# A change to a kernel

A Trainium2 kernel in raw Bass. Each change is traced through the code before it is run; then its result is given, and at the end why.

## The inputs

From the reference program:

~~~python
kernel_name = 'mk_adj_preln_d1_adj_r2_6f2ef9'
~~~

The reference program's inputs, by name, type and shape:

~~~text
x: float32 [16, 512, 384]
adj: float32 [16, 512, 512]
L0_gnn_Wl: float32 [2, 384, 384]
L0_gnn_bl: float32 [2, 384]
L0_gnn_Ws: float32 [2, 384, 384]
L0_gnn_bs: float32 [2, 384]
L0_gnn_Wr: float32 [2, 384, 384]
L0_gnn_br: float32 [2, 384]
L0_gnn_ln_w: float32 [2, 384]
L0_gnn_ln_b: float32 [2, 384]
~~~

## The kernel

This version passes the check below. Lines that stand in the diff are not repeated here, as marked.

~~~python
from contextlib import ExitStack
import concourse.bass as bass
from concourse import mybir
F32 = mybir.dt.float32
F32R = mybir.dt.float32r
ALU = mybir.AluOpType
ACT = mybir.ActivationFunctionType
P = 128
def build_digcn(nc, x, adj, wl_t, bl, ws_t, bs, wr_t, br, ln_w, ln_b, out):
    n_graphs, n_rows, dim = x.shape
    layers = wl_t.shape[0]
    pairs = n_graphs // 2
    TILES = n_rows // P
    KB = dim // P
# ... lines 15 to 30 stand in the diff
    FREED0 = CREDIT + KB
    off_at = [0, 3 * P, 5 * P]
    ctx = ExitStack()
    with ctx:
        def sb(name, shape, dt=F32):
            return ctx.enter_context(nc.sbuf_tensor(name, shape, dt))
        def sem(name):
            return ctx.enter_context(nc.semaphore(name))
# ... lines 39 to 45 stand in the diff
        bias = sb("bias", [P, layers, 3, dim])
        gamma = sb("gamma", [P, layers, dim])
        beta = sb("beta", [P, layers, dim])
        x_sb = [sb(f"x_{g}", [P, TILES, dim]) for g in "ab"]
        adj_sb = [sb(f"adj_{g}", [P, TILES, n_rows]) for g in "ab"]
        h = sb("h", [P, TILES, dim])
        ht_hi = sb("ht_hi", [P, 2, KB, n_rows], F32R)
        ht_lo = sb("ht_lo", [P, 2, KB, n_rows], F32R)
        u_off = sb("u_off", [P, 6 * P])
        e_sb = sb("e_sb", [P, TILES, n_rows])
        proj = sb("proj", [P, 2, 2 * dim])
        hw_hi = sb("hw_hi", [P, TILES, 2 * dim], F32R)
        hw_lo = sb("hw_lo", [P, TILES, 2 * dim], F32R)
        hs = sb("hs", [P, TILES, dim])
        et_hi = sb("et_hi", [P, 2, n_rows], F32R)
        et_lo = sb("et_lo", [P, 2, n_rows], F32R)
        dg = sb("dg", [P, 2, 2, 2, P], F32R)
        z = sb("z", [P, TILES, dim])
        diag_junk = sb("diag_junk", [P, TILES, P])
        neg_max = sb("neg_max", [P, TILES])
        z_sum = sb("z_sum", [P, TILES])
        e_sum = sb("e_sum", [P, TILES])
        e_diag = sb("e_diag", [P, TILES])
# ... lines 69 to 87 stand in the diff
        u_raw = sem("u_raw")
        u_full = sem("u_full")
        unit_ready = sem("unit_ready")
        off_copied = sem("off_copied")
        exp_done = sem("exp_done")
        hw_hi_done = sem("hw_hi_done")
        hw_lo_done = sem("hw_lo_done")
# ... lines 95 to 101 stand in the diff
        recip_done = sem("recip_done")
        bank_freed = sem("bank_freed")
        stats_done = sem("stats_done")
        aggr_done = sem("aggr_done")
# ... lines 106 to 116 stand in the diff
        consts = sem("consts")
        vec_loaded = sem("vec_loaded")
        w_loaded = [sem("w_loaded_even"), sem("w_loaded_odd")]
        w_hi_done = sem("w_hi_done")
        w_lo0_done = sem("w_lo0_done")
        w_lo1_done = sem("w_lo1_done")
        XS = 2 * TILES + 1
        def bank(s, unit):
            return rot_ps[(UNITS * s + unit) % ROT]
        def value(per_step, it, s, count):
            return it * (STEPS * per_step) + (per_step * s + count)
        def ready(it, s, unit):
            return value(UNITS, it, s, KB + unit + 1)
        def freed(it, s, unit):
            return value(UNITS, it, s, FREED0 + unit + 1)
        def all_pairs(eng, body):
            if pairs > 1:
                with eng.Fori(0, pairs - 1) as it:
                    body(it, False)
            body(pairs - 1, True)
        def rows(dram, graph):
            return dram[graph].rearrange("(t p) n -> p t n", p=P)
        w_parts = [wl_t, wr_t, ws_t]
        chunks = [(layer, kb) for layer in range(layers) for kb in range(KB)]
        z_flat = z[:, :, :].rearrange("p t n -> p (t n)")
        w_stages = [w_stage[:, :], z_flat[:, 0:3 * dim]]
        block = ctx.enter_context(nc.Block())
        @block.sync
        def _(sp):
            def load_w(c):
                layer, kb = chunks[c]
                for n, part in enumerate(w_parts):
                    sp.dma_start(w_stages[c % 2][:, n * dim:(n + 1) * dim],
                                 part[layer, kb * P:(kb + 1) * P, :]).then_inc(w_loaded[c % 2], 16)
            sp.dma_start(x_sb[0][:, :, :], rows(x, 0)).then_inc(x_loaded[0], 16)
            load_w(0)
            load_w(1)
            sp.dma_start(adj_sb[0][:, :, :], rows(adj, 0)).then_inc(adj_loaded[0], 16)
            for tile, vec in ((bias[:, :, 0, :], bl), (bias[:, :, 1, :], br), (bias[:, :, 2, :], bs),
                              (gamma[:, :, :], ln_w), (beta[:, :, :], ln_b)):
                sp.dma_start(tile, vec.partition_broadcast(P)).then_inc(vec_loaded, 16)
            sp.dma_start(x_sb[1][:, :, :], rows(x, 1)).then_inc(x_loaded[1], 16)
            for c in range(2, len(chunks)):
                if c - 2 < KB:
                    sp.wait_ge(w_lo0_done, c - 1)
                else:
                    sp.wait_ge(w_lo1_done, c - 1 - KB)
                load_w(c)
            sp.dma_start(adj_sb[1][:, :, :], rows(adj, 1)).then_inc(adj_loaded[1], 16)
            def pair(it, last):
                for g in range(2):
                    s = 2 + g
                    if not last:
                        sp.wait_ge(masked, value(TILES, it, s, TILES))
                        sp.dma_start(adj_sb[g][:, :, :], rows(adj, it * 2 + (2 + g))).then_inc(adj_loaded[g], 16)
                    sp.wait_ge(final_done, it * (2 * TILES) + TILES * (g + 1))
                    sp.dma_start(rows(out, it * 2 + g), z[:, :, :]).then_inc(out_stored, 16)
                    if not last:
                        sp.dma_start(x_sb[g][:, :, :], rows(x, it * 2 + (2 + g))).then_inc(x_loaded[g], 16)
            all_pairs(sp, pair)
            sp.wait_ge(out_stored, 16 * (n_graphs + 1))
        @block.tensor
        def _(pe):
            def products(dst, pairs_of_operands, first=True, last=True):
                n = len(pairs_of_operands)
                for m, (a_hi, a_lo, b_hi, b_lo) in enumerate(pairs_of_operands):
                    pe.matmul(dst, a_hi, b_hi, start=first and m == 0, stop=False)
# ... lines 184 to 194 stand in the diff
                for t in range(TILES):
                    done = pe.transpose(rot_ps[(db - KB) % ROT][:, t * P:(t + 1) * P],
                                        h[:, t, db * P:(db + 1) * P], ident[:, :])
# ... lines 198 to 215 stand in the diff
                             [(a_t[0][:, kb, lo:hi], a_t[1][:, kb, lo:hi],
                               a_t[0][:, kb, lo:n_rows], a_t[1][:, kb, lo:n_rows])
                              for kb in range(KB)]).then_inc(u_raw, 1)
                if s == 0:
                    pe.wait_ge(w_lo0_done, KB)
                if s == 2:
                    pe.wait_ge(w_lo1_done, KB)
                project(0, 0)
                project(0, 1)
                for t in range(1, TILES):
                    pe.wait_ge(off_copied, value(3, it, s, min(t + 1, 3)))
                    for above in range(t):
                        at = off_at[above] + (t - above - 1) * P
# ... lines 229 to 271 stand in the diff
            def split_ht(parity, banks):
                for db, (src, count, _) in enumerate(banks):
                    act.wait_ge(unit_ready, count)
                    act.activation(ht_hi[:, parity, db, :], src, ACT.Copy).then_inc(ht_hi_done, 1)
            x_norm(1, 0)
            split_ht(0, [(rot_ps[(db - KB) % ROT][:, :], db + 1, None) for db in range(KB)])
            for c, (layer, kb) in enumerate(chunks):
# ... lines 279 to 286 stand in the diff
                    act.activation(u_off[:, off_at[t]:off_at[t] + width], u_ps[t][:, (t + 1) * P:n_rows],
                                   ACT.Copy).then_inc(off_copied, 1)
                def exp(t):
# ... lines 290 to 304 stand in the diff
                        act.activation(h[:, t, :], z[:, t, :], ACT.Relu).then_inc(h_done, 1)
                elif s == 0:
# ... lines 307 to 326 stand in the diff
            def x_statistics(g):
                for t in range(TILES):
                    dve.bn_stats(x_stats[:, t, :], x_sb[g][:, t, :]).then_inc(x_stats_done, 1)
            def x_variance(count):
                for t in range(TILES):
# ... lines 332 to 337 stand in the diff
                for db, (src, count) in enumerate(banks):
                    dve.wait_ge(ht_hi_done, count)
                    low_part(ht_lo[:, parity, db, :], src, ht_hi[:, parity, db, :])
            dve.memset(diag_junk[:, :, :], 0.0).then_inc(bank_freed, CREDIT)
            dve.wait_ge(x_loaded[0], 16)
# ... lines 343 to 348 stand in the diff
                dve.tensor_tensor(w_lo[:, 0, c, :], w_stages[c % 2], w_hi[:, 0, c, :].bitcast(F32),
                                  ALU.subtract).then_inc(w_lo0_done, 1)
            dve.wait_ge(consts, 6)
# ... lines 352 to 358 stand in the diff
                        dve.wait_ge(off_copied, value(3, it, s, 1))
                    else:
                        dve.wait_ge(u_full, value(3, it, s, t))
                    dve.tensor_scalar(e_sb[:, t, :], u_ps[t][:, :], -scale, None, ALU.mult, ALU.min,
                                      accum_out=neg_max[:, t:t + 1]).then_inc(max_done, 1)
                def mask(t):
                    if t == 0:
                        dve.wait_ge(adj_loaded[g], it * 16 + 16)
                    dve.wait_ge(exp_done, value(TILES, it, s, t + 1))
                    dve.scalar_tensor_tensor(out=e_sb[:, t, :], in0=e_sb[:, t, :], scalar=1.0,
# ... lines 369 to 382 stand in the diff
                    dve.scalar_tensor_tensor(out=diag_junk[:, t, :], in0=e_sb[:, t, t * P:(t + 1) * P],
# ... lines 384 to 392 stand in the diff
                mask(1)
                project(1, 0)
                mask(2)
# ... lines 396 to 450 stand in the diff
                        dve.scalar_tensor_tensor(out=z[:, t, :], in0=z[:, t, :], scalar=0.0,
                                                 in1=x_sb[g][:, t, :], op0=ALU.max,
                                                 op1=ALU.add).then_inc(final_done, 1)
            all_pairs(dve, lambda it, last: [step(it, s, last) for s in range(STEPS)])
        @block.gpsimd
        def _(pool):
            pool.memset(ident[:, :], 0.0).then_inc(consts, 1)
            pool.memset(tri[:, :, :], 1.0).then_inc(consts, 1)
            pool.memset(minus_half[:, :], -0.5).then_inc(consts, 1)
            pool.wait_ge(consts, 3)
            pool.affine_select(out=ident[:, :], in_=ident[:, :], compare_op=ALU.not_equal, fill=1.0,
                               base=0, pattern=[[-1, P]], channel_multiplier=1).then_inc(consts, 1)
            pool.affine_select(out=tri[:, 0, :], in_=tri[:, 0, :], compare_op=ALU.is_gt, fill=0.0,
# ... lines 464 to 518 stand in the diff
    import concourse.bacc as bacc
    from concourse.bass_utils import run_bass_kernel_spmd
    nc = bacc.Bacc("TRN2", target_bir_lowering=False, num_devices=1)
    data = {
        "x": x, "adj": adj,
        "wl_t": np.transpose(L0_gnn_Wl, (0, 2, 1)), "bl": L0_gnn_bl,
        "ws_t": np.transpose(L0_gnn_Ws, (0, 2, 1)), "bs": L0_gnn_bs,
        "wr_t": np.transpose(L0_gnn_Wr, (0, 2, 1)), "br": L0_gnn_br,
        "ln_w": L0_gnn_ln_w, "ln_b": L0_gnn_ln_b,
    }
    arrays, args = {}, {}
    for name, value in data.items():
        a = np.ascontiguousarray(value)
        arrays[f"{name}_dram"] = a
        args[name] = nc.dram_tensor(f"{name}_dram", a.shape, mybir.dt.from_np(a.dtype), kind="ExternalInput").ap()
    args["out"] = nc.dram_tensor("out_dram", x.shape, F32, kind="ExternalOutput").ap()
    build_digcn(nc, **args)
    result = run_bass_kernel_spmd(nc, [arrays], core_ids=[0])
    return result.results[0]["out_dram"]
~~~

## The check

Each version is built for the chip and then run in the instruction-level simulator with its race detector on. The run must end, and the outputs must be finite and agree with the reference within bounds. A version can fail by a data race, a semaphore race, a deadlock, NaN or inf, wrong values, a read of memory that it has not written, or a refusal by the build. The simulator fills memory that was never written with NaN and refuses most reads of bytes that still belong to an earlier tile.

## Change 1, to the kernel above

~~~diff
--- before.py
+++ after.py
@@ -15,16 +15,11 @@
     scale = 1.0 / float(dim) ** 0.5
     STEPS = 2 * layers
     assert (TILES, layers) == (4, 2)
-    def unit_p(t, proj):
-        return 3 * t + proj
-    def unit_t(db):
-        return 3 * TILES + db
-    C_ORDER = [("E", 0), ("E", 1), ("C", 0), ("E", 2), ("C", 1), ("E", 3), ("C", 2), ("C", 3)]
-    def unit_e(i, t_units):
-        return 3 * TILES + t_units + C_ORDER.index(("E", i))
-    def unit_c(i, t_units):
-        return 3 * TILES + t_units + C_ORDER.index(("C", i))
-    UNITS = 3 * TILES + KB + len(C_ORDER)
+    ORDER = ([("P", t, n) for t in range(TILES) for n in range(3)][:-1]
+             + [("E", 0), ("P", TILES - 1, 2), ("E", 1)] + [("T", db) for db in range(KB)]
+             + [("C", 0), ("E", 2), ("C", 1), ("E", 3), ("C", 2), ("C", 3)])
+    ORDER_LAST = [u for u in ORDER if u[0] != "T"]
+    UNITS = len(ORDER)
     ROT = 4
     assert (UNITS * STEPS) % ROT == 0
     CREDIT = 8
@@ -39,7 +34,6 @@
         ident = sb("ident", [P, P])
         tri = sb("tri", [P, 2, P])
         minus_half = sb("minus_half", [P, TILES])
-        minus_one = sb("minus_one", [P, TILES])
         w_hi = sb("w_hi", [P, layers, KB, 3 * dim], F32R)
         w_lo = sb("w_lo", [P, layers, KB, 3 * dim], F32R)
         w_stage = sb("w_stage", [P, 3 * dim])
@@ -69,19 +63,15 @@
         den = sb("den", [P, TILES])
         recip = sb("recip", [P, TILES])
         recip_sq = sb("recip_sq", [P, TILES])
-        neg_recip = sb("neg_recip", [P, TILES])
         stats = sb("stats", [P, TILES, 6])
         mv = sb("mv", [P, TILES, 2])
         var_eps = sb("var_eps", [P, TILES])
         rstd = sb("rstd", [P, TILES])
         ln_scale = sb("ln_scale", [P, TILES])
-        neg_scale = sb("neg_scale", [P, TILES])
-        ln_shift = sb("ln_shift", [P, TILES])
         x_stats = sb("x_stats", [P, TILES, 6])
         x_mv = sb("x_mv", [P, TILES, 2])
         x_var_eps = sb("x_var_eps", [P, TILES])
         x_rstd = sb("x_rstd", [P, TILES])
-        x_neg_rstd = sb("x_neg_rstd", [P, TILES])
         x_shift = sb("x_shift", [P, TILES])
         u_ps = [ctx.enter_context(nc.psum_tensor(f"u_ps{t}", [P, n_rows], F32)) for t in range(TILES)]
         rot_ps = [ctx.enter_context(nc.psum_tensor(f"rot_ps{t}", [P, n_rows], F32)) for t in range(ROT)]
@@ -95,7 +85,6 @@
         h_done = sem("h_done")
         ht_hi_done = sem("ht_hi_done")
         et_hi_done = sem("et_hi_done")
-        z_done = sem("z_done")
         max_done = sem("max_done")
         masked = sem("masked")
         diag_done = sem("diag_done")
@@ -106,11 +95,13 @@
         var_done = sem("var_done")
         final_done = sem("final_done")
         dg_done = sem("dg_done")
-        coef_chain = sem("coef_chain")
-        gamma_done = sem("gamma_done")
+        centred = sem("centred")
+        scale_done = sem("scale_done")
         affine_done = sem("affine_done")
+        rstd_done = sem("rstd_done")
+        x_rstd_done = sem("x_rstd_done")
+        x_shift_done = sem("x_shift_done")
         x_stats_done = sem("x_stats_done")
-        x_chain = sem("x_chain")
         x_loaded = [sem(f"x_loaded_{g}") for g in "ab"]
         adj_loaded = [sem(f"adj_loaded_{g}") for g in "ab"]
         out_stored = sem("out_stored")
@@ -184,11 +175,6 @@
                     pe.matmul(dst, a_hi, b_lo, start=False, stop=False)
                     done = pe.matmul(dst, a_lo, b_hi, start=False, stop=last and m == n - 1)
                 return done
-            def transpose_h(s, db):
-                for t in range(TILES):
-                    done = pe.transpose(bank(s, unit_t(db))[:, t * P:(t + 1) * P],
-                                        h[:, t, db * P:(db + 1) * P], ident[:, :])
-                done.then_inc(unit_ready, 1)
             pe.wait_ge(consts, 6)
             pe.wait_ge(h_done, TILES)
             for db in range(KB):
@@ -198,18 +184,46 @@
                 done.then_inc(unit_ready, 1)
             pe.wait_ge(bank_freed, FREED0)
             def step(it, s, last):
-                t_units = 0 if last and s == STEPS - 1 else KB
+                order = ORDER_LAST if last and s == STEPS - 1 else ORDER
+                def unit(*what):
+                    return order.index(what)
                 cur, layer = s % 2, s // 2
                 a_t = [ht_hi[:, cur], ht_lo[:, cur]]
                 def project(t, n):
-                    pe.wait_ge(bank_freed, freed(it, s, unit_p(t, n) - ROT))
+                    pe.wait_ge(bank_freed, freed(it, s, unit("P", t, n) - ROT))
                     lo, hi = t * P, (t + 1) * P
                     cols = slice(n * dim, (n + 1) * dim)
-                    products(bank(s, unit_p(t, n))[:, 0:dim],
+                    products(bank(s, unit("P", t, n))[:, 0:dim],
                              [(a_t[0][:, kb, lo:hi], a_t[1][:, kb, lo:hi],
                                w_hi[:, layer, kb, cols], w_lo[:, layer, kb, cols])
                               for kb in range(KB)]).then_inc(unit_ready, 1)
-                pe.wait_ge(bank_freed, value(UNITS, it, s, FREED0 + unit_t(KB - 1) + 1 - UNITS))
+                def transpose_h(db):
+                    pe.wait_ge(bank_freed, freed(it, s, unit("T", db) - ROT))
+                    for t in range(TILES):
+                        done = pe.transpose(bank(s, unit("T", db))[:, t * P:(t + 1) * P],
+                                            h[:, t, db * P:(db + 1) * P], ident[:, :])
+                    done.then_inc(unit_ready, 1)
+                def transpose_e(i):
+                    pe.wait_ge(masked, value(TILES, it, s, i + 1))
+                    pe.wait_ge(bank_freed, freed(it, s, unit("E", i) - ROT))
+                    for j in range(TILES):
+                        done = pe.transpose(bank(s, unit("E", i))[:, j * P:(j + 1) * P],
+                                            e_sb[:, i, j * P:(j + 1) * P], ident[:, :])
+                    done.then_inc(unit_ready, 1)
+                def attend(i):
+                    pe.wait_ge(bank_freed, freed(it, s, unit("E", i)))
+                    dst = bank(s, unit("C", i))[:, 0:dim]
+                    for m, j in enumerate(j for j in range(TILES) if j != i):
+                        if i == 0:
+                            pe.wait_ge(hw_lo_done, value(TILES, it, s, j + 1))
+                        cols = slice((j < i) * dim, ((j < i) + 1) * dim)
+                        products(dst, [(et_hi[:, i % 2, j * P:(j + 1) * P], et_lo[:, i % 2, j * P:(j + 1) * P],
+                                        hw_hi[:, j, cols], hw_lo[:, j, cols])], first=m == 0, last=False)
+                    pe.wait_ge(dg_done, value(2 * TILES, it, s, 2 * (i + 1)))
+                    products(dst, [(dg[:, i % 2, 0, n, :], dg[:, i % 2, 1, n, :],
+                                    hw_hi[:, i, n * dim:(n + 1) * dim], hw_lo[:, i, n * dim:(n + 1) * dim])
+                                   for n in range(2)], first=False).then_inc(unit_ready, 1)
+                pe.wait_ge(bank_freed, value(UNITS, it, s, FREED0 + ORDER.index(("T", KB - 1)) + 1 - UNITS))
                 for t in range(TILES):
                     lo, hi = t * P, (t + 1) * P
                     products(u_ps[t][:, lo:n_rows],
@@ -229,43 +243,22 @@
                         done = pe.transpose(u_ps[t][:, above * P:(above + 1) * P],
                                             u_off[:, at:at + P], ident[:, :])
                     done.then_inc(u_full, 1)
-                for t in range(TILES):
-                    for n in range(3):
-                        if (t, n) not in ((0, 0), (0, 1)):
-                            project(t, n)
-                if t_units:
-                    pe.wait_ge(h_done, value(TILES, it, s, 2 * TILES))
-                    for db in range(KB):
-                        pe.wait_ge(bank_freed, freed(it, s, unit_t(db) - ROT))
-                        transpose_h(s, db)
-                for kind, i in C_ORDER:
-                    if kind == "E":
-                        pe.wait_ge(masked, value(TILES, it, s, i + 1))
-                        pe.wait_ge(bank_freed, freed(it, s, unit_e(i, t_units) - ROT))
-                        for j in range(TILES):
-                            done = pe.transpose(bank(s, unit_e(i, t_units))[:, j * P:(j + 1) * P],
-                                                e_sb[:, i, j * P:(j + 1) * P], ident[:, :])
-                        done.then_inc(unit_ready, 1)
-                        continue
-                    if i == 0:
-                        pe.wait_ge(hw_lo_done, value(TILES, it, s, TILES))
-                    pe.wait_ge(bank_freed, freed(it, s, unit_e(i, t_units)))
-                    dst = bank(s, unit_c(i, t_units))[:, 0:dim]
-                    off_diagonal = [(et_hi[:, i % 2, j * P:(j + 1) * P], et_lo[:, i % 2, j * P:(j + 1) * P],
-                                     hw_hi[:, j, (j < i) * dim:((j < i) + 1) * dim],
-                                     hw_lo[:, j, (j < i) * dim:((j < i) + 1) * dim])
-                                    for j in range(TILES) if j != i]
-                    products(dst, off_diagonal, last=False)
-                    pe.wait_ge(dg_done, value(2 * TILES, it, s, 2 * (i + 1)))
-                    diagonal = [(dg[:, i % 2, 0, n, :], dg[:, i % 2, 1, n, :],
-                                 hw_hi[:, i, n * dim:(n + 1) * dim], hw_lo[:, i, n * dim:(n + 1) * dim])
-                                for n in range(2)]
-                    products(dst, diagonal, first=False).then_inc(unit_ready, 1)
+                for what in order[2:]:
+                    if what[0] == "P":
+                        project(*what[1:])
+                    elif what[0] == "T":
+                        if what[1] == 0:
+                            pe.wait_ge(h_done, value(TILES, it, s, 2 * TILES))
+                        transpose_h(what[1])
+                    elif what[0] == "E":
+                        transpose_e(what[1])
+                    else:
+                        attend(what[1])
             all_pairs(pe, lambda it, last: [step(it, s, last) for s in range(STEPS)])
         @block.scalar
         def _(act):
             def x_norm(count, g):
-                act.wait_ge(x_chain, count * 3)
+                act.wait_ge(x_shift_done, count)
                 for t in range(TILES):
                     act.activation(h[:, t, :], x_sb[g][:, t, :], ACT.Relu, bias=x_shift[:, t:t + 1],
                                    scale=x_rstd[:, t:t + 1]).then_inc(h_done, 1)
@@ -279,8 +272,9 @@
                 act.wait_ge(w_loaded[c % 2], 48 * (c // 2 + 1))
                 act.activation(w_hi[:, layer, kb, :], w_stages[c % 2], ACT.Copy).then_inc(w_hi_done, 1)
             def step(it, s, last):
-                t_units = 0 if last and s == STEPS - 1 else KB
-                layer = s // 2
+                order = ORDER_LAST if last and s == STEPS - 1 else ORDER
+                def unit(*what):
+                    return order.index(what)
                 def copy_off(t):
                     act.wait_ge(u_raw, value(TILES, it, s, t + 1))
                     width = (TILES - 1 - t) * P
@@ -290,15 +284,18 @@
                     act.wait_ge(max_done, value(TILES, it, s, t + 1))
                     act.activation(e_sb[:, t, :], u_ps[t][:, :], ACT.Exp, bias=neg_max[:, t:t + 1],
                                    scale=scale, accum_out=z_sum[:, t:t + 1]).then_inc(exp_done, 1)
-                copy_off(0)
-                copy_off(1)
-                exp(0)
-                copy_off(2)
-                for t in range(1, TILES):
+                for t in range(TILES - 1):
+                    copy_off(t)
+                for t in range(TILES):
                     exp(t)
-                for t in range(TILES):
-                    act.wait_ge(bank_freed, freed(it, s, unit_p(t, 1)))
+                def split_proj(t):
+                    act.wait_ge(bank_freed, freed(it, s, unit("P", t, 1)))
                     act.activation(hw_hi[:, t, :], proj[:, t % 2, :], ACT.Copy).then_inc(hw_hi_done, 1)
+                def split_e(i):
+                    act.wait_ge(unit_ready, ready(it, s, unit("E", i)))
+                    act.activation(et_hi[:, i % 2, :], bank(s, unit("E", i))[:, :], ACT.Copy).then_inc(et_hi_done, 1)
+                for t in range(TILES - 1):
+                    split_proj(t)
                 if s in (1, 2):
                     for t in range(TILES):
                         act.wait_ge(affine_done, value(TILES, it, s, t + 1 - TILES))
@@ -307,20 +304,14 @@
                     x_norm(it * 2 + 2, 1)
                 elif not last:
                     x_norm(it * 2 + 3, 0)
-                if t_units:
-                    split_ht(1 - s % 2, [(bank(s, unit_t(db))[:, :], ready(it, s, unit_t(db)), None)
+                split_proj(TILES - 1)
+                split_e(0)
+                split_e(1)
+                if order is ORDER:
+                    split_ht(1 - s % 2, [(bank(s, unit("T", db))[:, :], ready(it, s, unit("T", db)), None)
                                          for db in range(KB)])
-                for i in range(TILES):
-                    act.wait_ge(unit_ready, ready(it, s, unit_e(i, t_units)))
-                    act.activation(et_hi[:, i % 2, :], bank(s, unit_e(i, t_units))[:, :], ACT.Copy).then_inc(et_hi_done, 1)
-                if s in (0, 3):
-                    act.wait_ge(out_stored, it * 32 + 16 * (1 + (s == 3)))
-                else:
-                    act.wait_ge(h_done, value(TILES, it, s, 2 * TILES))
-                act.wait_ge(coef_chain, value(4, it, s, 4))
-                for t in range(TILES):
-                    act.activation(z[:, t, :], hs[:, t, :], ACT.Identity, bias=ln_shift[:, t:t + 1],
-                                   scale=ln_scale[:, t:t + 1]).then_inc(z_done, 1)
+                split_e(2)
+                split_e(3)
             all_pairs(act, lambda it, last: [step(it, s, last) for s in range(STEPS)])
         @block.vector
         def _(dve):
@@ -332,6 +323,10 @@
                     dve.bn_aggr(x_mv[:, t, :], x_stats[:, t, :]).then_inc(x_stats_done, 1)
                 dve.wait_ge(x_stats_done, (count - 1) * XS + 2 * TILES)
                 dve.tensor_scalar(x_var_eps[:, :], x_mv[:, :, 1], 1e-5, None, ALU.add).then_inc(x_stats_done, 1)
+            def x_coefficients(count):
+                dve.wait_ge(x_rstd_done, count)
+                dve.scalar_tensor_tensor(out=x_shift[:, :], in0=x_mv[:, :, 0], scalar=-1.0, in1=x_rstd[:, :],
+                                         op0=ALU.mult, op1=ALU.mult).then_inc(x_shift_done, 1)
             def low_part(dst, src, hi):
                 dve.tensor_tensor(dst, src, hi.bitcast(F32), ALU.subtract).then_inc(bank_freed, 1)
             def split_ht(parity, banks):
@@ -343,6 +338,7 @@
             x_statistics(0)
             dve.wait_ge(x_stats_done, TILES)
             x_variance(1)
+            x_coefficients(1)
             split_ht(0, [(rot_ps[(db - KB) % ROT][:, :], db + 1) for db in range(KB)])
             for c in range(KB):
                 dve.wait_ge(w_hi_done, c + 1)
@@ -352,7 +348,9 @@
             dve.wait_ge(vec_loaded, 5 * 16)
             dve.wait_ge(bank_freed, CREDIT)
             def step(it, s, last):
-                t_units = 0 if last and s == STEPS - 1 else KB
+                order = ORDER_LAST if last and s == STEPS - 1 else ORDER
+                def unit(*what):
+                    return order.index(what)
                 g, layer = s % 2, s // 2
                 def row_max(t):
                     if t == 0:
@@ -369,14 +367,14 @@
                                              in1=adj_sb[g][:, t, :], op0=ALU.mult, op1=ALU.mult,
                                              accum_out=e_sum[:, t:t + 1]).then_inc(masked, 1)
                 def project(t, n):
-                    dve.wait_ge(unit_ready, ready(it, s, unit_p(t, n)))
+                    dve.wait_ge(unit_ready, ready(it, s, unit("P", t, n)))
                     if n == 2:
                         dst = hs[:, t, :]
                     else:
                         if n == 0 and t >= 2:
                             dve.wait_ge(hw_lo_done, value(TILES, it, s, t - 1))
                         dst = proj[:, t % 2, n * dim:(n + 1) * dim]
-                    dve.tensor_tensor(dst, bank(s, unit_p(t, n))[:, 0:dim], bias[:, layer, n, :],
+                    dve.tensor_tensor(dst, bank(s, unit("P", t, n))[:, 0:dim], bias[:, layer, n, :],
                                       ALU.add).then_inc(bank_freed, 1)
                 def diagonal(t):
                     dve.wait_ge(masked, value(TILES, it, s, t + 1))
@@ -384,9 +382,9 @@
                                              scalar=1.0, in1=ident[:, :], op0=ALU.mult, op1=ALU.mult,
                                              accum_out=e_diag[:, t:t + 1]).then_inc(diag_done, 1)
                 row_max(0)
-                mask(0)
                 project(0, 0)
                 project(0, 1)
+                mask(0)
                 for t in range(1, TILES):
                     row_max(t)
                 project(0, 2)
@@ -396,55 +394,75 @@
                 project(1, 1)
                 mask(3)
                 project(1, 2)
-                for t in range(TILES):
-                    diagonal(t)
-                for n in range(3):
-                    project(2, n)
                 dve.wait_ge(masked, value(TILES, it, s, TILES))
                 dve.scalar_tensor_tensor(out=den[:, :], in0=z_sum[:, :], scalar=1e-10, in1=e_sum[:, :],
                                          op0=ALU.mult, op1=ALU.add).then_inc(recip_done, 1)
-                dve.wait_ge(recip_done, value(4, it, s, 1))
+                dve.wait_ge(recip_done, value(3, it, s, 1))
                 dve.reciprocal(recip[:, :], den[:, :]).then_inc(recip_done, 1)
-                dve.wait_ge(recip_done, value(4, it, s, 2))
-                dve.tensor_tensor(recip_sq[:, :], recip[:, :], recip[:, :], ALU.mult).then_inc(recip_done, 1)
                 count, x_from = {0: (it * 2 + 2, 1), 3: (it * 2 + 3, 0)}.get(s, (None, None))
-                if s == 3 and last:
+                if order is not ORDER:
                     count = None
                 if count is not None:
                     dve.wait_ge(x_loaded[x_from], it * 16 + (16 if s == 0 else 32))
                     x_statistics(x_from)
-                project(3, 0)
+                project(2, 0)
                 if count is not None:
                     dve.wait_ge(x_stats_done, (count - 1) * XS + TILES)
-                project(3, 1)
+                project(2, 1)
                 if count is not None:
                     x_variance(count)
-                project(3, 2)
-                if t_units:
-                    split_ht(1 - s % 2, [(bank(s, unit_t(db))[:, :], value(KB, it, s, KB + db + 1))
-                                         for db in range(KB)])
-                for kind, i in C_ORDER:
-                    if kind == "E":
-                        dve.wait_ge(et_hi_done, value(TILES, it, s, i + 1))
-                        low_part(et_lo[:, i % 2, :], bank(s, unit_e(i, t_units))[:, :], et_hi[:, i % 2, :])
-                        continue
+                project(2, 2)
+                if count is not None:
+                    x_coefficients(count)
+                for t in range(TILES):
+                    diagonal(t)
+                def split_e(i):
+                    dve.wait_ge(et_hi_done, value(TILES, it, s, i + 1))
+                    low_part(et_lo[:, i % 2, :], bank(s, unit("E", i))[:, :], et_hi[:, i % 2, :])
+                def finish(i):
                     if i == 0:
                         dve.wait_ge(diag_done, value(TILES, it, s, TILES))
-                    dve.wait_ge(unit_ready, ready(it, s, unit_c(i, t_units)))
+                    dve.wait_ge(unit_ready, ready(it, s, unit("C", i)))
                     dve.scalar_tensor_tensor(out=hs[:, i, :], in0=hs[:, i, :], scalar=e_diag[:, i:i + 1],
-                                             in1=bank(s, unit_c(i, t_units))[:, 0:dim], op0=ALU.mult,
+                                             in1=bank(s, unit("C", i))[:, 0:dim], op0=ALU.mult,
                                              op1=ALU.add).then_inc(bank_freed, 1)
-                    dve.wait_ge(bank_freed, freed(it, s, unit_c(i, t_units)))
+                    dve.wait_ge(bank_freed, freed(it, s, unit("C", i)))
                     dve.bn_stats(stats[:, i, :], hs[:, i, :]).then_inc(stats_done, 1)
+                for what in order[order.index(("P", 3, 0)):]:
+                    if what[0] == "P":
+                        project(*what[1:])
+                    elif what == ("T", 0):
+                        split_ht(1 - s % 2, [(bank(s, unit("T", db))[:, :], value(KB, it, s, KB + db + 1))
+                                             for db in range(KB)])
+                    elif what[0] == "E":
+                        split_e(what[1])
+                    elif what[0] == "C":
+                        finish(what[1])
                 dve.wait_ge(stats_done, value(TILES, it, s, TILES))
-                dve.tensor_scalar(neg_recip[:, :], recip[:, :], -1.0, None, ALU.mult).then_inc(recip_done, 1)
+                dve.tensor_tensor(recip_sq[:, :], recip[:, :], recip[:, :], ALU.mult).then_inc(recip_done, 1)
                 for i in range(TILES):
                     dve.bn_aggr(mv[:, i, :], stats[:, i, :]).then_inc(aggr_done, 1)
-                dve.wait_ge(recip_done, value(4, it, s, 4))
+                dve.wait_ge(recip_done, value(3, it, s, 3))
                 for i in range(TILES):
                     dve.wait_ge(aggr_done, value(TILES, it, s, i + 1))
                     dve.tensor_scalar(var_eps[:, i:i + 1], mv[:, i, 1:2], recip_sq[:, i:i + 1], 1e-12,
                                       ALU.mult, ALU.add).then_inc(var_done, 1)
+                if s in (0, 3):
+                    dve.wait_ge(out_stored, it * 32 + 16 * (1 + (s == 3)))
+                else:
+                    dve.wait_ge(h_done, value(TILES, it, s, 2 * TILES))
+                for t in range(TILES):
+                    dve.scalar_tensor_tensor(out=z[:, t, :], in0=hs[:, t, :], scalar=mv[:, t, 0:1],
+                                             in1=gamma[:, layer, :], op0=ALU.subtract,
+                                             op1=ALU.mult).then_inc(centred, 1)
+                dve.wait_ge(rstd_done, value(1, it, s, 1))
+                dve.tensor_tensor(ln_scale[:, :], rstd[:, :], recip[:, :], ALU.mult).then_inc(scale_done, 1)
+                dve.wait_ge(scale_done, value(1, it, s, 1))
+                for t in range(TILES):
+                    dve.wait_ge(centred, value(TILES, it, s, t + 1))
+                    dve.scalar_tensor_tensor(out=z[:, t, :], in0=z[:, t, :], scalar=ln_scale[:, t:t + 1],
+                                             in1=beta[:, layer, :], op0=ALU.mult,
+                                             op1=ALU.add).then_inc(affine_done, 1)
                 if layer == 1:
                     for t in range(TILES):
                         dve.wait_ge(affine_done, value(TILES, it, s, t + 1))
@@ -464,55 +482,39 @@
                                base=0, pattern=[[-1, P]], channel_multiplier=1).then_inc(consts, 1)
             pool.affine_select(out=tri[:, 1, :], in_=tri[:, 1, :], compare_op=ALU.is_gt, fill=0.0,
                                base=0, pattern=[[1, P]], channel_multiplier=-1).then_inc(consts, 1)
-            pool.memset(minus_one[:, :], -1.0).then_inc(consts, 1)
-            pool.memset(neg_recip[:, :], 0.0).then_inc(out_stored, 16)
-            pool.wait_ge(consts, 7)
-            def x_coefficients(count):
-                base = (count - 1) * 3
+            pool.memset(rstd[:, :], 0.0).then_inc(out_stored, 16)
+            def x_rstd_of(count):
                 pool.wait_ge(x_stats_done, count * XS)
-                pool.tensor_tensor(x_rstd[:, :], x_var_eps[:, :], minus_half[:, :], ALU.pow).then_inc(x_chain, 1)
-                pool.wait_ge(x_chain, base + 1)
-                pool.tensor_tensor(x_neg_rstd[:, :], x_rstd[:, :], minus_one[:, :], ALU.mult).then_inc(x_chain, 1)
-                pool.wait_ge(x_chain, base + 2)
-                pool.tensor_tensor(x_shift[:, :], x_neg_rstd[:, :], x_mv[:, :, 0], ALU.mult).then_inc(x_chain, 1)
-            x_coefficients(1)
+                pool.tensor_tensor(x_rstd[:, :], x_var_eps[:, :], minus_half[:, :], ALU.pow).then_inc(x_rstd_done, 1)
+            x_rstd_of(1)
             for c in range(KB, 2 * KB):
                 pool.wait_ge(w_hi_done, c + 1)
                 pool.tensor_tensor(w_lo[:, 1, c - KB, :], w_stages[c % 2],
                                    w_hi[:, 1, c - KB, :].bitcast(F32), ALU.subtract).then_inc(w_lo1_done, 1)
             pool.wait_ge(vec_loaded, 5 * 16)
             def step(it, s, last):
-                t_units = 0 if last and s == STEPS - 1 else KB
-                layer = s // 2
-                for t in range(TILES):
+                order = ORDER_LAST if last and s == STEPS - 1 else ORDER
+                def unit(*what):
+                    return order.index(what)
+                for t in range(TILES):
+                    if t == 2 and s == 0:
+                        x_rstd_of(it * 2 + 2)
+                    elif t == 2 and s == 3 and not last:
+                        x_rstd_of(it * 2 + 3)
                     pool.wait_ge(hw_hi_done, value(TILES, it, s, t + 1))
                     pool.tensor_tensor(hw_lo[:, t, :], proj[:, t % 2, :], hw_hi[:, t, :].bitcast(F32),
                                        ALU.subtract).then_inc(hw_lo_done, 1)
-                if s == 0:
-                    x_coefficients(it * 2 + 2)
-                elif s == 3 and not last:
-                    x_coefficients(it * 2 + 3)
                 for i in range(TILES):
                     for part, src in enumerate((et_hi, et_lo)):
                         if part == 0:
                             pool.wait_ge(et_hi_done, value(TILES, it, s, i + 1))
                         else:
-                            pool.wait_ge(bank_freed, freed(it, s, unit_e(i, t_units)))
+                            pool.wait_ge(bank_freed, freed(it, s, unit("E", i)))
                         block_t = src[:, i % 2, i * P:(i + 1) * P].bitcast(F32)
                         pool.tensor_tensor(dg[:, i % 2, part, :, :], block_t.unsqueeze(1).to_broadcast([P, 2, P]),
                                            tri[:, :, :], ALU.mult).then_inc(dg_done, 1)
                 pool.wait_ge(var_done, value(TILES, it, s, TILES))
-                pool.tensor_tensor(rstd[:, :], var_eps[:, :], minus_half[:, :], ALU.pow).then_inc(coef_chain, 1)
-                pool.wait_ge(coef_chain, value(4, it, s, 1))
-                pool.tensor_tensor(neg_scale[:, :], rstd[:, :], neg_recip[:, :], ALU.mult).then_inc(coef_chain, 1)
-                pool.tensor_tensor(ln_scale[:, :], rstd[:, :], recip[:, :], ALU.mult).then_inc(coef_chain, 1)
-                pool.wait_ge(coef_chain, value(4, it, s, 2))
-                pool.tensor_tensor(ln_shift[:, :], neg_scale[:, :], mv[:, :, 0], ALU.mult).then_inc(coef_chain, 1)
-                for t in range(TILES):
-                    pool.wait_ge(z_done, value(TILES, it, s, t + 1))
-                    pool.tensor_tensor(z[:, t, :], z[:, t, :], gamma[:, layer, :], ALU.mult).then_inc(gamma_done, 1)
-                    pool.wait_ge(gamma_done, value(TILES, it, s, t + 1))
-                    pool.tensor_tensor(z[:, t, :], z[:, t, :], beta[:, layer, :], ALU.add).then_inc(affine_done, 1)
+                pool.tensor_tensor(rstd[:, :], var_eps[:, :], minus_half[:, :], ALU.pow).then_inc(rstd_done, 1)
             all_pairs(pool, lambda it, last: [step(it, s, last) for s in range(STEPS)])
 def kernel(x, adj, L0_gnn_Wl, L0_gnn_bl, L0_gnn_Ws, L0_gnn_bs, L0_gnn_Wr, L0_gnn_br, L0_gnn_ln_w, L0_gnn_ln_b):
     import numpy as np
~~~

### Trace

1. Hunks in order.
 - `ORDER`, `ORDER_LAST` and `UNITS = len(ORDER)` replace the unit formulas. Every `rot_ps` bank number and every `unit_ready`/`bank_freed` target moves.
 - `minus_one`, `neg_recip`, `neg_scale`, `ln_shift` and `x_neg_rstd` go. `z_done`, `coef_chain`, `gamma_done` and `x_chain` go. `centred`, `scale_done`, `rstd_done`, `x_rstd_done` and `x_shift_done` arrive.
 - Tensor: `transpose_h`, `transpose_e` and `attend` are functions, issued by `order[2:]`; `attend` takes `hw_lo_done` per `j`.
 - Scalar: `copy_off` comes first, `split_proj(3)` moves after the h work, `split_e(0)` and `split_e(1)` come before `split_ht`; the z affine goes.
 - Vector: `x_coefficients`, later `mask(0)`, later diagonals, order-driven tail, z affine in two passes.
 - GpSimd: in `step` only the powers, `hw_lo` and `dg` remain; the 16 credit on `out_stored` rides on a memset of `rstd`.

2. Unit numbers. Eleven P units take 0..10, then E0=11, P(3,2)=12, E1=13. `KB` is `dim // P`. For KB=2: T0=14, T1=15, C0=16, E2=17, C1=18, E3=19, C2=20, C3=21, UNITS=22. 22·4=88 is divisible by 4, so that assertion holds. The staging loop `for c in range(2, len(chunks))` with its waits has work only when `layers * KB > 2`, which points to KB of at least 2. KB=1 is kept as a second case.

3. Does the Vector queue free banks in the order of `ORDER`? It frees P(0,0)..P(2,2), nine units. The loop from `order.index(("P", 3, 0))` then gives P(3,0), P(3,1), E0, P(3,2), E1, both T in one `split_ht`, C0, E2 and so on. ("T",1) matches no branch, so T1 is freed once. The counts agree with `freed(...)`. `ORDER_LAST` drops T in the same place, giving C0=14, E2=15, C1=16, E3=17, C2=18, C3=19.

4. Does each reuse of a rotating bank wait for its former user, four units back? `project`, `transpose_h` and `transpose_e` wait for `unit(...) - ROT`. At s=1, P(0,0) waits for the unit four before the step's end, E... at 18, which is C1; that is its bank's former user. These close.

5. `attend` is different: `pe.wait_ge(bank_freed, freed(it, s, unit("E", i)))`. It waits for E_i, not for its own C unit minus 4. With the old order E0, E1, C0, the former user was E0-2, freed earlier. Now, for KB=2:
 - C0=16, former user 12, wait reaches 11.
 - C1=18, former user 14, wait reaches 13.
 - C2=20, former user 16, wait reaches 17: closed.
 - C3=21, former user 17, wait reaches 19: closed.

6. Can another wait cover unit 12 before C0? At it=0, s=0, bank_freed begins this step at FREED0=10. C0 waits for 10+11+1=22. P(3,2)'s drain is the increment to 23. The Tensor queue's earlier waits are T0 for unit 10 (21) and T1 for unit 11 (22). The h wait comes from Scalar activations that are issued before `split_proj(3)`, which itself needs only P(3,1). The first off-diagonal product waits `hw_lo_done` at 2 for j=1; later ones at 3 and 4. `hw_lo` of tile 3 comes from columns P(3,0) and P(3,1), not P(3,2), which goes to `hs`. The `dg_done` wait stands after three products have been written, and GpSimd's dg(0) needs only E0 freed. None of them includes the 23rd increment.

7. What stands on the other side? Vector issues `split_e(0)` (increment to 22), then `project(3, 2)`, which reads `bank(s, 12)[:, 0:dim]`. C0 writes `bank(s, 16)[:, 0:dim]`, the same bank, 12 mod 4 = 16 mod 4 = 0 at s=0. At 22 the Tensor queue may run T1 and then C0's `start=True` matmul while the drain is still reading. The Trainium skill's PSUM page says that two engines on one bank and quadrant are not arbitrated and must be guarded by semaphore. No such edge exists here.

8. Could C1 be covered? C1=18 shares the bank of T0=14. E2 waits for 13, C1 waits for E1=13. C0's matmuls finish before it on the queue, but they carry no wait for T0's drain. The `split_ht` subtraction on Vector reads T0 and is also unordered with C1's first product. A middle step, s=1, has base 22: units 34 and 38 share bank 2 with the same gap. In the final step, C0=14 has former user 10 and waits for 11, and C1=16 has former user 12 and waits for 13, so only that step is clean.

9. Case KB=1: T0=14, C0=15 (former 11, wait 11), C1=17 (former 13, wait 13). That would be closed. For KB=3: C0=17, former user E1=13, while T2 waits only for 12 and C0 for 11, so it is open again. The finding depends on KB being at least 2, as the chunk staging indicates.

10. Is there a cycle in the new order? Scalar's `x_norm` needs `x_shift_done`, which needs `x_rstd_done`. GpSimd runs that power after `hw_lo` tiles 0 and 1, which need `hw_hi` 2, already sent. Scalar's `split_proj(2)` needs P(2,1), freed before `x_coefficients` waits. Vector's `project(3, 0)` waits `hw_lo_done` 2. No cycle.

11. Shared operands. `et_hi[:, 0]` is overwritten by `split_e(2)` after E2 is ready, which follows C0 on the Tensor queue, itself after dg(0). `recip_sq` lost its explicit wait for `recip_done` 2, but a wait on the later Vector increment `stats_done` precedes it. Writing z at s=1 and s=2 waits for the Relu reads through `h_done`; at s=0 and s=3 for `out_stored`. `mv` is waited through `aggr_done`, `rstd` through `rstd_done`.

12. Values. z becomes (hs-mean)·gamma·(rstd·recip)+beta, the same algebra as before; operands are SBUF with `[P, 1]` scalars, legal for Vector. No build refusal is visible.

13. Weighing. The missing edge is C0 against P(3,2)'s drain, repeated by C1 against T0's drain, from the first step on. A race detector should meet it before any value is compared. The remaining doubt is the value of `KB`. The forecast is a data race in PSUM.

Verdict before the run: it fails with a data race (chance of passing: 12 in 100).

### Result

The version failed with a data race.

~~~text
PsumBankConflict: PSUM bank conflict (core 0): PE WRITE(rot_ps1) and the earlier Activation READ(rot_ps1) both use PSUM bank 5, partitions 0-31, and nothing orders them: the earlier instruction is Activation instruction #30 and engine PE is only synchronized with Activation instructions through #29.
Prior Instruction I-2727 : ACT Activation wait:S[unit_ready]>=R[Activation_tmp_2724] out=[dt.float32r@et_hi_set+512:[[1024, 128], [1, 512]]] in=[dt.float32@rot_ps1_set:[[512, 128], [1, 512]], 0, 1, 0] func=ActivationFunctionType.Copy  update:S[et_hi_done]++1
Current Instruction I-420 :  PE Matmult wait:S[hw_lo_done]>=R[PE_tmp_384] out=[dt.float32@rot_ps1_set:[[512, 128], [1, 384]]] in=[dt.float32r@hw_hi_set+768:[[3072, 128], [1, 384]], dt.float32r@et_hi_set+128:[[1024, 128], [1, 128]]] start_tensor_calc=True stop_tensor_calc=False tile_size=(128, 128) tile_position=(0, 0) 
~~~

## Trying a fix

Step 9 of the trace, its `KB` of 3. The Matmult reads `hw_hi_set+768` and `et_hi_set+128`: C0, unit 17, in `rot_ps1`. Activation read #30 fills `et_hi_set+512` from E1, unit 13. `attend` needs unit 13 before C0 and, by the same slip, unit 15 before C1.

~~~diff
--- before.py
+++ after.py
@@ -212,5 +212,5 @@
                     done.then_inc(unit_ready, 1)
                 def attend(i):
-                    pe.wait_ge(bank_freed, freed(it, s, unit("E", i)))
+                    pe.wait_ge(bank_freed, freed(it, s, max(unit("E", i), unit("C", i) - ROT)))
                     dst = bank(s, unit("C", i))[:, 0:dim]
                     for m, j in enumerate(j for j in range(TILES) if j != i):
~~~

C0 now waits for E1's drain and C1 for T1's; Vector frees a unit only after `et_hi_done` or `ht_hi_done`, so Scalar's read is covered too. C2, C3 and the last step keep their targets. Vector frees units 13 and 15 before `finish(0)`, and neither needs C0, so no cycle appears. No count or space changes. The remaining risk is a race elsewhere in the reordered queues that the first one hid; none was found in the printed lines. Chance of passing: 86 in 100.

The patched version passed the check.

The run confirms the patch in the simulator; the patched version was not run on a chip. It cures the fault and keeps the new order, giving up only the overlap of C0 with E1's drain and of C1 with T1's. No run tested the C1 half alone. The forecast's "Vector frees a unit only after `et_hi_done` or `ht_hi_done`" is false for P and C units, which wait for `unit_ready`; it holds for E and T.

## Why change 1 failed

The rule is that two engines may not overlap in one PSUM bank and quadrant; it is in the message and in the Trainium skill's PSUM page. Before the change the T units stood before E0, so C0's former user was T1 and C1's was E0. Both lay below the E unit that `attend` waited for, and Vector's in-order releases covered them. By that page, a chip run that meets the overlap can end with error 1004 and wrong values.

The trace in hindsight. The verdict was right. Step 5 decided it by comparing each C unit's wait with its former user; step 9 named the reported pair, "C0=17, former user E1=13". The worked numbers assumed KB=2, a guess; the printed shape of `x`, [16, 512, 384], and the message's 384 columns settle it at 3.

With that KB, step 7's "No such edge exists here" is false: T2's wait reaches unit 12, P(3,2). Step 13's "The missing edge is C0 against P(3,2)'s drain, repeated by C1 against T0's drain" is false: C0 meets E1, and E2's wait covers T0, so C1's gap is against T1=15. `FREED0` is 11, not step 6's 10, and step 8's "base 22" is 23. Step 1's "Every `rot_ps` bank number and every `unit_ready`/`bank_freed` target moves" is false: `UNITS` stays 23, units 0 to 10 stay where they were, and so do C0=17 and all units after it; only P(3,2), the T units, E0 and E1 are renumbered.

To carry over. When units sharing rotating PSUM banks are reordered, recompute for every unit the release count of the unit ROT places earlier, and check that the wait before its first write, or an earlier wait of the same queue, reaches it; a wait aimed at an input unit need not.
